# A change to a kernel

A Trainium2 kernel in Tile. Each change is traced through the code before it is run; then its result is given, and at the end why.

## The inputs

From the reference program:

~~~python
kernel_name = 'mk_recurrent_d2_jaxref_r4_4890a3'
~~~

The reference program's inputs, by name, type and shape:

~~~text
L0_attn_x: float32 [4, 1024, 512]
L0_attn_Wqkv: float32 [512, 1536]
L0_attn_bqkv: float32 [1536]
L0_attn_Wout: float32 [512, 512]
L0_attn_bout: float32 [512]
L0_attn_slopes: float32 [16]
L0_ffn_w_fc: float32 [2048, 512]
L0_ffn_w_proj: float32 [512, 2048]
L1_attn_wq: float32 [512, 512]
L1_attn_wk: float32 [512, 512]
L1_attn_wv: float32 [512, 512]
L1_attn_wo: float32 [512, 512]
L1_ffn_wq_gate: int32 [1408, 512]
L1_ffn_s_gate: float32 [1408]
L1_ffn_wq_up: int32 [1408, 512]
L1_ffn_s_up: float32 [1408]
L1_ffn_wq_down: int32 [512, 1408]
L1_ffn_s_down: float32 [512]
~~~

## The kernel

This version passes the check below. Parts that the changes do not touch are left out, as marked.

~~~python
import math
from collections import deque
from contextlib import ExitStack
import numpy as np
import concourse.bass as bass
import concourse.tile as tile
from concourse import mybir
from concourse.masks import make_identity
from concourse._compat import with_exitstack
F32 = mybir.dt.float32
F32R = mybir.dt.float32r
I32 = mybir.dt.int32
AF = mybir.ActivationFunctionType
ALU = mybir.AluOpType
AX = mybir.AxisListType
P = 128
B, N, D = 4, 1024, 512
NT = B * N
H, HD = 16, 32
KD = D // P
NTILE = NT // P
BLK = 512
TPB = BLK // P
NBLK = NT // BLK
FF0 = 2048
FF1 = 1408
NH1 = FF1 // P
QEPS = 1e-6
@with_exitstack
def kernel_body(ctx, tc, ins, out):
    nc = tc.nc
    PSUM = bass.MemoryType.PSUM
    const = ctx.enter_context(tc.tile_pool(name="const", bufs=1))
    dram = ctx.enter_context(tc.tile_pool(name="dram", bufs=1, space=bass.MemoryType.DRAM))
    x_t = ins["x"].rearrange("(t p) d -> t p d", p=P)
    out_t = out.rearrange("(t p) d -> t p d", p=P)
    psum = None
    def big(name):
        return psum.tile([P, 2, 512], F32, tag="big", name=name)
    def acc(name):
        return psum.tile([P, 512], F32, tag="acc", name=name)
    def tr(name):
        return psum.tile([P, 4, P], F32, tag="tr", name=name)
    x1 = dram.tile([NT, D], F32, tag="x1", name="x1")
    x1_t = x1.rearrange("(t p) d -> t p d", p=P)
    s0 = dram.tile([NT, D], F32, tag="s0", name="s0")
    s0_t = s0.rearrange("(t p) d -> t p d", p=P)
    ident = const.tile([P, P], F32, tag="ident", name="ident")
    make_identity(nc, ident)
    ones = const.tile([P, P], F32, tag="ones", name="ones")
    nc.vector.memset(ones, 1.0)
    eps5 = const.tile([P, 1], F32, tag="eps5", name="eps5")
    nc.vector.memset(eps5, 1e-5)
    eps6 = const.tile([P, 1], F32, tag="eps6", name="eps6")
    nc.vector.memset(eps6, 1e-6)
    onesr = const.tile([P, P], F32R, tag="onesr", name="onesr")
    nc.vector.tensor_copy(onesr, ones)
    xpool = ctx.enter_context(tc.tile_pool(name="xn", bufs=2, reuse_waits="tile"))
    def xpair(name):
        return [xpool.tile([P, KD, BLK], F32, tag=f"xp{n}", name=f"{name}_{n}") for n in range(2)]
    layer0 = ctx.enter_context(ExitStack())
    st0 = [const.tile([P, TPB, 4], F32, tag=f"st0_{i}", name=f"st0_{i}") for i in range(NBLK)]
    st1 = const.tile([P, NTILE, 2], F32, tag="st1", name="st1")
    shift = const.tile([P, NTILE], F32, tag="shift", name="shift")
    one_i = const.tile([P, TPB], I32, tag="one_i", name="one_i")
    nc.vector.memset(one_i, 1)
    xnT_d = [dram.tile([KD, P, N], F32, tag=f"xnT{b}", name=f"xnT_d{b}") for b in range(B)]
    def moments(pool, src, dst, name):
        n = src.shape[1] // 512
        bs = pool.tile([P, n, 6], F32, tag=f"bs{n}", name=f"bs_{name}")
        for c in range(n):
            nc.vector.bn_stats(bs[:, c, :], src[:, c * 512 : (c + 1) * 512])
        nc.vector.bn_aggr(dst, bs.rearrange("p c s -> p (c s)"))
    def inv_std(v, eps):
        nc.scalar.activation(v, v, AF.Sqrt, bias=eps)
        nc.vector.reciprocal(v, v)
    def root(v, eps, pool, name):
        n = v.shape[1]
        w = pool.tile([P, 3, n], F32, tag="rw", name=f"rw_{name}")
        bits = pool.tile([P, n], I32, tag="rb", name=f"rb_{name}")
# ... lines 81 to 85 left out
        for it in range(4):
# ... lines 87 to 90 left out
            y = to
    def transpose_to(dst, src, name, on_scalar):
        t = tr(f"tr_{name}")
        for k in range(4):
            nc.tensor.transpose(t[:, k, :], src[:, k * P : (k + 1) * P], ident)
        if on_scalar:
            nc.scalar.copy(dst, t)
        else:
            nc.vector.tensor_copy(dst, t)
    NH0 = FF0 // P
    f0w = layer0.enter_context(tc.tile_pool(name="f0w", bufs=1, reuse_waits="tile"))
    f0s = layer0.enter_context(tc.tile_pool(name="f0s", bufs=2, reuse_waits="tile"))
    wfc = [f0w.tile([P, FF0], F32R, tag=f"wfc{k}", name=f"wfc{k}") for k in range(KD)]
    wpj0 = 10
    wpj = [f0w.tile([P, D], F32R, tag=f"wpj{c}", name=f"wpj{c}") for c in range(wpj0)]
# ... lines 106 to 112 left out
    gam = {n: f0w.tile([P, 4], F32, tag=f"gam_{n}", name=f"gam_{n}") for n in chunks}
    part0 = {n: f0w.tile([P, NH0], F32, tag=f"part_{n}", name=f"part_{n}") for n in chunks}
    def raw0(n, c, use):
        w = f0s.tile([P, D], F32, tag="raw", name=f"raw_{n}{c}_{use}")
        nc.sync.dma_start(out=w, in_=chunks[n][c])
        return w
    def magnitude(n, c):
        nc.vector.tensor_reduce(
            part0[n][:, c : c + 1], raw0(n, c, 0), AX.X, ALU.add, apply_absolute_value=True
        )
    def thresholds(n):
        tot = tr(f"tot_{n}")[:, 0, :]
        nc.tensor.matmul(tot[:, :NH0], lhsT=ones, rhs=part0[n], start=True, stop=True)
        g = gam[n]
        nc.vector.tensor_reduce(g[:, 0:1], tot[:, :NH0], AX.X, ALU.add)
        nc.vector.tensor_scalar(g[:, 0:1], g[:, 0:1], 1.0 / (FF0 * D), None, ALU.mult)
        nc.vector.tensor_scalar(g[:, 1:2], g[:, 0:1], QEPS, 0.5, ALU.add, ALU.mult)
        nc.vector.tensor_scalar(g[:, 2:3], g[:, 1:2], -1.0, None, ALU.mult)
        nc.vector.tensor_scalar(g[:, 3:4], g[:, 0:1], 0.5, None, ALU.mult)
    def ternary(n, c, dst):
        w = raw0(n, c, 1)
        neg = f0s.tile([P, D], F32, tag="neg", name=f"neg_{n}{c}", bufs=1)
        nc.vector.tensor_scalar(neg, w, gam[n][:, 2:3], None, ALU.is_lt)
        nc.vector.scalar_tensor_tensor(dst, w, gam[n][:, 1:2], neg, ALU.is_gt, ALU.subtract)
# ... lines 137 to 151 left out
    with ExitStack() as es:
        psum = es.enter_context(
            tc.tile_pool(name="psum0", bufs=2, space=PSUM, reuse_waits="tile")
        )
        wp = es.enter_context(tc.tile_pool(name="a0w", bufs=1, reuse_waits="tile"))
        p2 = es.enter_context(tc.tile_pool(name="a0", bufs=2, reuse_waits="tile"))
        xt = {}
        def load_x(blk):
            for i in range(TPB):
                t = blk * TPB + i
                xt[t] = p2.tile([P, D], F32, tag="x", name=f"x0_{t}", bufs=4)
                nc.sync.dma_start(out=xt[t], in_=x_t[t])
        load_x(0)
        wqkv = []
        held = [w.rearrange("p k n -> p (k n)") for j in range(2) for w in xpair(f"wqkv{j}")]
# ... lines 167 to 170 left out
        bqk = wp.tile([P, 8], F32, tag="bqk", name="bqk")
# ... lines 172 to 174 left out
        slb = wp.tile([P, H], F32, tag="slb", name="slb")
        nc.sync.dma_start(out=slb, in_=ins["slopes"].partition_broadcast(P))
        slp = wp.tile([P, 4], F32, tag="slp", name="slp")
        nc.sync.dma_start(out=slp, in_=ins["slopes_p"])
        bdmask = wp.tile([P, P], F32, tag="bdmask", name="bdmask")
        nc.sync.dma_start(out=bdmask, in_=ins["c_bdmask"])
        kj = wp.tile([P, 1], F32, tag="kj", name="kj")
# ... lines 182 to 184 left out
        wout = wp.tile([P, KD, D], F32, tag="wout", name="wout")
        nc.sync.dma_start(out=wout, in_=ins["Wout"].rearrange("(k p) n -> p k n", p=P))
        dec = wp.tile([P, H, P], F32, tag="dec", name="dec")
        qdec = held[0][:, 3 * D :].rearrange("p (g i) -> p g i", i=P)
        kdec = wp.tile([P, H], F32, tag="kdec", name="kdec")
        blkdec = wp.tile([P, 4], F32, tag="blkdec", name="blkdec")
        with tc.tile_pool(name="decw", bufs=1) as dp:
            cst = dp.tile([P, 3, P], F32, tag="cst", name="cst")
# ... lines 193 to 204 left out
        state = [wp.tile([P, TPB + 1, P], F32, tag=f"st{g}", name=f"state{g}") for g in range(4)]
        xnTs, vs, oTs = {}, {}, {}
        def moments0(blk):
            st = st0[blk]
            for i in range(TPB):
                t = blk * TPB + i
                moments(p2, xt[t], st[:, i, 0:2], f"a{t}")
            nc.vector.tensor_copy(st[:, :, 2], st[:, :, 1])
            inv_std(st[:, :, 1], eps5)
            nc.vector.tensor_tensor(st[:, :, 3], st[:, :, 1], st[:, :, 1], ALU.mult)
            nc.vector.tensor_tensor(st[:, :, 3], st[:, :, 3], st[:, :, 2], ALU.mult)
            inv_std(st[:, :, 3], eps6)
            nc.vector.tensor_tensor(st[:, :, 3], st[:, :, 3], st[:, :, 1], ALU.mult)
            xnTs[blk] = p2.tile([P, KD, BLK], F32, tag="xnT", name=f"xnT0_{blk}")
        def turn0(blk, i):
            st = st0[blk]
            t = blk * TPB + i
            xn = p2.tile([P, D], F32, tag="xn", name=f"xn0_{t}")
            nc.vector.tensor_scalar(
                xn, xt.pop(t), st[:, i, 0:1], st[:, i, 1:2], ALU.subtract, ALU.mult
            )
            transpose_to(xnTs[blk][:, :, i * P : (i + 1) * P], xn, f"x0_{t}", True)
        def values(blk, i):
            if i == 0:
                vs[blk] = p2.tile([P, TPB, D], F32, tag="v", name=f"v0_{blk}")
            a = acc(f"v0ps_{blk}_{i}")
            for k in range(KD):
                nc.tensor.matmul(
                    a, lhsT=xnTs[blk][:, k, i * P : (i + 1) * P], rhs=wqkv[k][:, 2 * D : 3 * D],
                    start=(k == 0), stop=(k == KD - 1),
                )
            nc.vector.tensor_tensor(vs[blk][:, i, :], a, vb, ALU.add)
        def output(blk, i):
            a = acc(f"wo0_{blk}_{i}")
            for g in range(4):
                nc.tensor.matmul(
                    a, lhsT=oTs[blk, g][:, i * P : (i + 1) * P], rhs=wout[:, g, :],
                    start=(g == 0), stop=(g == 3),
                )
            s = p2.tile([P, D], F32, tag="s", name=f"s0_{blk}_{i}")
            nc.vector.tensor_tensor(s, a, boutb, ALU.add)
            nc.sync.dma_start(out=s0_t[blk * TPB + i], in_=s)
        def project(blk, g):
            nm = f"{blk}_{g}"
            qT = p2.tile([P, BLK], F32, tag="qT", name=f"qT0_{nm}")
            kT = p2.tile([P, BLK], F32, tag="kT", name=f"kT0_{nm}")
# ... lines 251 to 260 left out
            qd = p2.tile([P, TPB, P], F32, tag="qd", name=f"qd0_{nm}")
# ... lines 262 to 266 left out
        def turn_k(blk, g, kT):
# ... lines 268 to 271 left out
            kd = p2.tile([P, TPB, P], F32, tag="kd", name=f"kd0_{nm}", bufs=1)
# ... lines 273 to 301 left out
        def scores(blk, g, qT, kT):
# ... lines 303 to 313 left out
            for pair in range(2):
                pt = p2.tile([P, 2, TPB, P], F32, tag="pt", name=f"pt0_{nm}_{pair}", bufs=3)
# ... lines 316 to 323 left out
        def outs(blk, g, qd, pts):
# ... lines 325 to 342 left out
            oTs[blk, g] = p2.tile([P, BLK], F32, tag="oT", name=f"oT0_{nm}", bufs=6)
            nc.scalar.copy(oTs[blk, g], o)
        es.enter_context(tc.manual_schedule(engines={mybir.EngineType.PE}))
# ... lines 346 to 355 left out
        for n, (blk, g) in enumerate(steps):
# ... lines 357 to 385 left out
    with ExitStack() as es:
        pp = es.enter_context(
            tc.tile_pool(name="psumf0", bufs=1, space=PSUM, reuse_waits="tile")
        )
        p2 = es.enter_context(tc.tile_pool(name="f0", bufs=2, reuse_waits="tile"))
        def tr0(name):
            return pp.tile([P, KD, P], F32, tag="tr", name=name)
        xparts, hparts, sums, mvs, x1s, xnTp = {}, {}, {}, {}, {}, {}
        xparts[0] = xpair("xp_0")
        for c in range(wpj0, NH0):
            wpj.append(p2.tile([P, D], F32R, tag=f"wpj{c}", name=f"wpj{c}", bufs=1))
        rows = p2.tile([P, D], F32, tag="rows", name="rows", bufs=1)
        def prep_in(blk, i):
# ... lines 399 to 402 left out
            if blk:
                x = p2.tile([P, D], F32, tag="x", name=f"x0f_{t}")
            else:
                x = f0s.tile([P, D], F32, tag="raw", name=f"x0f_{t}")
            nc.sync.dma_start(out=x, in_=x_t[t])
            xq = p2.tile([P, D], F32, tag="xn" if blk == 0 and i % 2 else "xq", name=f"xq_{t}")
# ... lines 409 to 412 left out
        def turn_in(blk, i, xq):
            if blk:
                tp = tr0(f"tr_xq_{blk}_{i}")
            else:
                tp = pp.tile([P, D], F32, tag="pj", name=f"tr_xq_{blk}_{i}", bufs=5)
                tp = tp.rearrange("p (k c) -> p k c", c=P)
            for k in range(KD):
                nc.tensor.transpose(tp[:, k, :], xq[:, k * P : (k + 1) * P], ident)
            hi, lo = [a[:, :, i * P : (i + 1) * P] for a in xparts[blk]]
            nc.scalar.copy(hi.bitcast(F32R), tp)
            nc.vector.tensor_tensor(lo.bitcast(F32R), tp, hi, ALU.subtract)
        before = None
        def hidden(blk, c):
            nonlocal before
            xp = xparts[blk]
            a = pp.tile([P, BLK], F32, tag="fc", name=f"fc_{blk}_{c}", bufs=2)
# ... lines 429 to 434 left out
            h = p2.tile([P, BLK], F32, tag="h", name=f"h_{blk}_{c}", bufs=3)
            nc.scalar.activation(h, a, AF.Gelu, scale=gam["fc"][:, 0:1])
            hp = [
                p2.tile([P, BLK], F32R, tag=f"hp{n}", name=f"hp{n}_{blk}_{c}", bufs=10)
# ... lines 439 to 441 left out
            sq = p2.tile([P, BLK], F32, tag="sq", name=f"sq_{blk}_{c}")
            nc.scalar.activation(sq, h, AF.Square)
            nc.vector.tensor_tensor(hp[1], h, hp[0].bitcast(F32), ALU.subtract)
            if c == 0:
                sums[blk] = p2.tile([P, 2, BLK], F32, tag="sums", name=f"sums_{blk}")
# ... lines 447 to 455 left out
        def stats(blk):
# ... lines 457 to 464 left out
            mv = mvs[blk] = p2.tile([P, 4, TPB], F32, tag="mv", name=f"mv_{blk}")
# ... lines 466 to 473 left out
        ds = {}
        def proj(blk, i, c):
            t = blk * TPB + i
            if c == 0:
                ds[i] = pp.tile([P, D], F32, tag="pj", name=f"pj_{t}", bufs=5)
            for n in range(2):
                nc.tensor.matmul(
                    ds[i], lhsT=hparts[blk, c][n][:, i * P : (i + 1) * P], rhs=wpj[c],
                    start=(c == 0 and n == 0), stop=(c == NH0 - 1 and n == 1),
                )
        def gate(blk, i):
            t = blk * TPB + i
            mv = mvs[blk]
            last = blk == NBLK - 1 and i >= 2
            x = p2.tile([P, D], F32, tag="x" if last else "xr", name=f"x0r_{t}")
            nc.sync.dma_start(out=x, in_=x_t[t])
            s = p2.tile([P, D], F32, tag="xq" if last else "s", name=f"s0_{t}")
            nc.sync.dma_start(out=s, in_=s0_t[t])
            sc = mv[:, 3, i : i + 1]
            y = p2.tile([P, D], F32, tag="y", name=f"y0_{t}")
            nc.vector.scalar_tensor_tensor(y, rows, mv[:, 0, i : i + 1], ds.pop(i), ALU.mult, ALU.add)
            th = x1s[t] = p2.tile([P, D], F32, tag="th", name=f"th0_{t}", bufs=5)
            nc.scalar.activation(th, y, AF.Tanh, scale=sc)
            nc.vector.scalar_tensor_tensor(th, th, 1.0, y, ALU.add, ALU.mult)
            nc.vector.scalar_tensor_tensor(th, th, sc, s, ALU.mult, ALU.mult)
            nc.gpsimd.tensor_tensor(th, th, x, ALU.add)
            nc.sync.dma_start(out=x1_t[t], in_=th)
            moments(p2, th, st1[:, t, :], f"c{t}")
        def norm1(blk):
            ts = slice(blk * TPB, (blk + 1) * TPB)
            root(st1[:, ts, 1], 1e-5, p2, f"n{blk}")
            nc.vector.scalar_tensor_tensor(
                shift[:, ts], st1[:, ts, 0], -1.0, st1[:, ts, 1], ALU.mult, ALU.mult
            )
        def turn_out(blk, i):
            t = blk * TPB + i
            if i == 0:
                xnTp[blk] = p2.tile([P, KD, BLK], F32, tag="xnTp", name=f"xnTp_{blk}", bufs=1)
            xn = p2.tile([P, D], F32, tag="xn", name=f"xn1_{t}")
# ... lines 513 to 525 left out
        es.enter_context(tc.manual_schedule(engines={mybir.EngineType.PE}))
# ... lines 527 to 529 left out
        for g in range(NH0 * NBLK + 2 + 2 * TPB):
# ... lines 531 to 550 left out
            if blk and c % 2 and c < 2 * TPB:
                gate(blk - 1, c // 2)
            if blk and (c == 12 or (blk == NBLK and c == 9)):
                norm1(blk - 1)
            if pending and c % 3 == 0:
                pending()
                pending = None
            if 0 < blk < NBLK and c >= 14:
                turn_out(blk - 1, c - 14)
            if blk >= 2 and c in (0, 2):
                turn_out(blk - 2, 2 + c // 2)
    layer0.close()
    s1 = dram.tile([NT, D], F32, tag="s1", name="s1")
    s1_t = s1.rearrange("(t p) d -> t p d", p=P)
    with ExitStack() as es:
        pp = es.enter_context(
            tc.tile_pool(name="psuma", bufs=1, space=PSUM, reuse_waits="tile")
        )
        w0 = es.enter_context(tc.tile_pool(name="a1w", bufs=1, reuse_waits="tile"))
        wp = es.enter_context(tc.tile_pool(name="a1c", bufs=1, reuse_waits="tile"))
        p2 = es.enter_context(tc.tile_pool(name="a1", bufs=2, reuse_waits="tile"))
        def ring(name):
            return pp.tile([P, 2, 512], F32, tag="ring", name=name, bufs=3)
        def acc1(name):
            return pp.tile([P, 512], F32, tag="acc1", name=name)
        TB = N // P
        QKS = 1.0 / math.sqrt(HD)
        W, xnTs, heads = {}, {}, {}
        def load1(b):
            xnTs[b] = xpair(f"xnT1_{b}")
            for h in range(2):
                load = nc.sync.dma_start(
                    out=xnTs[b][h],
                    in_=xnT_d[b].rearrange("k p n -> p k n")[:, :, h * BLK : (h + 1) * BLK],
                )
                if b:
                    tc.keep_in_program_order(load)
        for n in ("wk", "wq", "wv", "wo"):
            W[n] = w0.tile([P, KD, D], F32, tag=n, name=n)
# ... lines 590 to 594 left out
        cs = w0.tile([P, 2, N], F32, tag="cs", name="cs")
# ... lines 596 to 598 left out
        second = wp.tile([P, 1], F32, tag="second", name="second")
        nc.sync.dma_start(out=second, in_=ins["c_second"])
        partner = []
        for i in range(2):
            m2 = wp.tile([P, TPB, P], F32, tag=f"m2_{i}", name=f"m2_{i}")
            nc.vector.memset(m2, 0.0)
            twice.append(m2)
            rr = wp.tile([P, 512], F32, tag=f"rr_{i}", name=f"rr_{i}")
            nc.vector.memset(rr, 0.0)
            partner.append(rr)
        def cols4(out, lhsT, rhs, start, stop):
            for r0 in range(0, P, HD):
                nc.tensor.matmul(
                    out[r0 : r0 + HD, :], lhsT=lhsT[:, r0 : r0 + HD], rhs=rhs,
                    start=start, stop=stop,
                )
        def late(i):
            t = NTILE - TPB + i
            x = p2.tile([P, D], F32, tag="x", name=f"x1_{t}", bufs=1)
            nc.sync.dma_start(out=x, in_=x1_t[t])
            xn = p2.tile([P, D], F32, tag="xn", name=f"xn1_{t}", bufs=1)
            nc.scalar.activation(
                xn, x, AF.Identity, bias=shift[:, t : t + 1], scale=st1[:, t, 1:2]
            )
            return xn
        def late_turn(i, xn):
            cols = slice((TB - TPB + i) * P, (TB - TPB + i + 1) * P)
            tp = acc1(f"tr_x1_l{i}").rearrange("p (k c) -> p k c", c=P)
            for k in range(KD):
                nc.tensor.transpose(tp[:, k, :], xn[:, k * P : (k + 1) * P], ident)
            xt = p2.tile([P, KD, P], F32, tag="xt", name=f"xt_l{i}", bufs=1)
            nc.scalar.copy(xt, tp)
            nc.sync.dma_start(out=xnT_d[B - 1].rearrange("k p n -> p k n")[:, :, cols], in_=xt)
        def heads_in(b, g, bank):
            nm = f"{b}_{g}"
            v = p2.tile([P, TB, P], F32, tag="v", name=f"v1_{nm}", bufs=3)
            kT = p2.tile([P, N], F32, tag="wkT", name=f"wkT1_{nm}", bufs=3)
            qT = p2.tile([P, N], F32, tag="wqT", name=f"wqT1_{nm}", bufs=3)
            heads[b, g] = v, kT, qT
            def turned(n, dst, half):
# ... lines 639 to 649 left out
                raw = p2.tile([P, 512], F32, tag="raw", name=f"raw_{n}_{nm}_{half}")
# ... lines 651 to 678 left out
            ]
        def total(z, part, kb, n):
            for h in range(4):
                nc.tensor.matmul(
                    z[h * HD : (h + 1) * HD, :], lhsT=ones[:, :HD], rhs=part[:, h, :],
                    start=(kb == 0), stop=(kb == n - 1),
                )
        def divide(u, yr, z):
            b, g, qh = u
            zs = p2.tile([P, 512], F32, tag="zs", name=f"zs_{b}_{g}_{qh}", bufs=1)
            nc.scalar.copy(zs, z)
            yT = p2.tile([P, 512], F32, tag=f"yT{qh}", name=f"yT_{b}_{g}_{qh}", bufs=5 + qh)
            for c in range(TPB):
                cols = slice(c * P, (c + 1) * P)
                nc.vector.reciprocal(zs[:, cols], zs[:, cols])
            nc.gpsimd.tensor_tensor(yT, yr, zs, ALU.mult)
            yTs[b][g, qh] = yT
        def wo_out(b, qh, yT, bank):
            def chain(i):
                a = bank(f"wo1_{b}_{i}")
                c0 = (i % TPB) * P
                for g in range(4):
                    for j in range(2):
                        cols = slice(j * 256, (j + 1) * 256)
                        cols4(
                            a[:, cols], yT[g, qh][:, c0 : c0 + P], W["wo"][:, g, cols],
                            g == 0 and j == 0, g == 3 and j == 1,
                        )
                        if g < 3 or j == 0:
                            yield
                so = p2.tile([P, D], F32, tag="so", name=f"so_{b}_{i}")
                nc.scalar.copy(so, a)
                nc.sync.dma_start(out=s1_t[b * TB + i], in_=so)
                yield
            return [chain(i) for i in range(qh * TPB, (qh + 1) * TPB)]
        spots = 0
        def spread(name):
            nonlocal spots
            spots += 1
            return ring(name)[:, 0, :] if spots % 2 else acc1(name)
        def advance(parts):
            nonlocal chain
            for _ in range(parts):
                if chain is not None:
                    next(chain)
# ... lines 724 to 736 left out
        def turn_max(u):
            tp = acc1(f"tr_m_{u}")
            for i in range(TPB):
                nc.tensor.transpose(tp[:, i * P : (i + 1) * P], twice[u % 2][:, i, :], ident)
            mf = p2.tile([P, 512], F32, tag="mf", name=f"mf_{u}", bufs=1)
            nc.scalar.copy(mf, tp)
            mh = p2.tile([P, 512], F32R, tag="mh", name=f"mh_{u}", bufs=1)
            nc.scalar.copy(mh, mf)
            mTs[u] = p2.tile([P, 512], F32R, tag="mT", name=f"mT_{u}")
            nc.vector.scalar_tensor_tensor(
                mTs[u], mh.bitcast(F32), second, mf, ALU.mult, ALU.add
            )
        def expo(u, kb, pT):
            b, g, qh = units[u]
            _, kT, qT = heads[b, g]
            sks = [ring(f"sk_{u}_{kb}_{pair}") for pair in range(2)]
            for h in range(4):
                r = slice(h * HD, (h + 1) * HD)
                nc.tensor.matmul(
                    sks[h // 2][:, h % 2, :], lhsT=kT[r, kb * P : (kb + 1) * P],
                    rhs=qT[r, qh * 512 : (qh + 1) * 512], start=True, stop=False,
                )
            for h in range(4):
                r = slice(h * HD, h * HD + 2)
                nc.tensor.matmul(
                    sks[h // 2][:, h % 2, :], lhsT=onesr[r, :], rhs=mTs[u][r, :],
                    start=False, stop=True,
                )
            for pair in range(2):
                nc.scalar.activation(
                    pT[:, 2 * pair : 2 * pair + 2, :], sks[pair], AF.Exp, scale=QKS
                )
        def weigh(u, kb, pT, y):
            v = heads[units[u][0], units[u][1]][0]
            for h in range(4):
                r = slice(h * HD, (h + 1) * HD)
                nc.tensor.matmul(
                    y[r, :], lhsT=v[:, kb, r], rhs=pT[:, h, :],
                    start=(kb == 0), stop=(kb == TB - 1),
                )
        es.enter_context(tc.manual_schedule(engines={mybir.EngineType.PE}))
        units = [(b, g, qh) for b in range(B) for g in range(4) for qh in range(2)]
        nu, LAG = len(units), TB + 2
        yTs = {b: {} for b in range(B)}
        chain = None
        for c in heads_in(0, 0, spread):
            chain = c
            advance(8)
        must, spare = deque(), deque()
        mx, mTs, pTs, ys, parts, lates, soon = {}, {}, {}, {}, {}, {}, {}
        for s in range(TB * nu + LAG + 1):
            e = s - LAG
            if s % (2 * TB) == 0 and s < TB * nu:
                assert not must
                n = s // (2 * TB) + 1
# ... lines 792 to 808 left out
            if s < TB * nu:
                u, j = divmod(s, TB)
                if j == 0:
                    mx[u] = p2.tile([P, TPB, 4, 2], F32, tag="mx", name=f"mx_{u}")
                for pair in range(2):
                    top(u, j, pair, mx[u])
                if j == TB - 1:
                    m2 = twice[u % 2].rearrange("p q (h c) -> p q h c", c=HD)
                    for c in range(2):
                        nc.vector.tensor_reduce(m2[:, :, :, c], mx[u], AX.X, ALU.max, negate=True)
                    del mx[u]
            if 1 <= e <= TB * nu:
                u, kb = divmod(e - 1, TB)
                if kb == 0:
                    ys[u] = pp.tile([P, 512], F32, tag="y", name=f"y_{u}")
                weigh(u, kb, pTs[e - 1], ys[u])
                if u == nu - 1:
                    if kb == 0:
                        z_last = acc1("z_last")
                    total(z_last, pTs[e - 1], kb, TB)
                pTs.pop(e - 2, None)
                if kb == TB - 1:
                    yr = p2.tile([P, 512], F32, tag="yr", name=f"yr_{u}", bufs=1)
                    nc.scalar.copy(yr, ys[u])
                    ys[u] = yr
                    if u == nu - 1:
                        divide(units[u], yr, z_last)
            held = 0
            if s % TB == 0 and 0 < s <= TB * nu:
                turn_max(s // TB - 1)
            elif s % TB == 4 and 0 <= s // TB - 2 < nu - 1:
                u = s // TB - 2
                z = ring(f"z_{u}")[:, 0, :] if s >= TB * nu else acc1(f"z_{u}")
                total(z, parts.pop(u), 0, 1)
                divide(units[u], ys.pop(u), z)
                b, g, qh = units[u]
                if g == 3:
                    soon[s + 4] = b, qh, yTs[b]
            elif s in lates:
                late_turn(*lates.pop(s))
            else:
                held = 1
                advance(1)
            if 0 <= e < TB * nu:
                u, kb = divmod(e, TB)
                pT = pTs[e] = p2.tile([P, 4, 512], F32, tag="pT", name=f"pT_{e}", bufs=3)
                expo(u, kb, pT)
                if u == nu - 1:
                    pass
                elif kb == 1:
                    parts[u] = p2.tile([P, 4, 512], F32, tag="part", name=f"part_{u}")
                    nc.gpsimd.tensor_tensor(parts[u], pTs[e - 1], pT, ALU.add)
                elif kb:
                    nc.gpsimd.tensor_tensor(parts[u], parts[u], pT, ALU.add)
            advance(4 - held)
        for new in [*soon.values(), (*units[-1][::2], yTs[B - 1])]:
            spare.extend(wo_out(*new, spread))
        for chain in spare:
            advance(8)
    def ffn1_slots():
        pp = es1.enter_context(
            tc.tile_pool(name="psumf1", bufs=1, space=PSUM, reuse_waits="tile")
        )
        wp = es1.enter_context(tc.tile_pool(name="f1w", bufs=1, reuse_waits="tile"))
        p2 = es1.enter_context(tc.tile_pool(name="f1", bufs=2, reuse_waits="tile"))
        es1.enter_context(tc.manual_schedule(engines={mybir.EngineType.PE}))
        def prep2(blk):
            b, h = divmod(blk, 2)
            xs = p2.tile([P, KD, BLK], F32, tag="xs", name=f"xs_{blk}", bufs=1)
            xp = [a.bitcast(F32R) for a in xpair(f"xp1_{blk}")]
            for k in range(KD):
                nc.sync.dma_start(out=xs[:, k, :], in_=xnT_d[b][k, :, h * BLK : (h + 1) * BLK])
                nc.scalar.copy(xp[0][:, k, :], xs[:, k, :])
                nc.vector.tensor_tensor(
                    xp[1][:, k, :], xs[:, k, :], xp[0][:, k, :].bitcast(F32), ALU.subtract
                )
            return xp
        ws = {}
        def weight(n, c):
            q = p2.tile([P, KD, P], I32, tag="wint", name=f"{n}_int{c}", bufs=4)
            if n == "down":
                src = ins["wq_downT"][c * P : (c + 1) * P, :].rearrange("p (k n) -> p k n", n=P)
            else:
                src = ins[f"wq_{n}T"][:, c * P : (c + 1) * P].rearrange("(k p) n -> p k n", p=P)
            nc.sync.dma_start(out=q, in_=src)
            w = ws[n, c] = wp.tile([P, KD, P], F32R, tag=f"{n}{c}", name=f"w{n}{c}")
            nc.vector.tensor_scalar(w, q, -128.0, None, ALU.add)
        xp = prep2(0)
        sg = wp.tile([P, NH1], F32, tag="sg", name="sg")
        nc.sync.dma_start(out=sg, in_=ins["s_gate"])
        su = wp.tile([P, NH1], F32, tag="su", name="su")
        nc.sync.dma_start(out=su, in_=ins["s_up"])
        for c in range(NH1 + 2):
            for n, d in (("gate", c), ("up", c), ("down", c - 2)):
                if 0 <= d < NH1:
                    weight(n, d)
        sdb = wp.tile([P, D], F32, tag="sdb", name="sdb")
        nc.sync.dma_start(out=sdb, in_=ins["s_down"].partition_broadcast(P))
        sg2 = wp.tile([P, NH1], F32, tag="sg2", name="sg2")
        nc.vector.tensor_scalar(sg2, sg, 0.5, None, ALU.mult)
        sgu = wp.tile([P, NH1], F32, tag="sgu", name="sgu")
        nc.vector.tensor_tensor(sgu, sg2, su, ALU.mult)
        hparts, ds = {}, {}
        def gated(blk, c, xp):
            gu = []
            for n in ("gate", "up"):
                a = pp.tile([P, BLK], F32, tag="gu", name=f"{n}_{blk}_{c}", bufs=3)
                for k in range(KD):
                    for m in range(2):
                        nc.tensor.matmul(
                            a, lhsT=ws[n, c][:, k, :], rhs=xp[m][:, k, :],
                            start=(k == 0 and m == 0), stop=(k == KD - 1 and m == 1),
                        )
                gu.append(a)
            h = p2.tile([P, BLK], F32, tag="h", name=f"h1_{blk}_{c}", bufs=3)
            nc.scalar.activation(h, gu[0], AF.Tanh, scale=sg2[:, c : c + 1])
            nc.vector.scalar_tensor_tensor(h, h, 1.0, gu[0], ALU.add, ALU.mult)
            nc.vector.scalar_tensor_tensor(h, h, sgu[:, c : c + 1], gu[1], ALU.mult, ALU.mult)
            hp = [
                p2.tile([P, BLK], F32R, tag=f"hp{n}", name=f"hp1{n}_{blk}_{c}", bufs=10)
                for n in range(2)
            ]
            nc.scalar.copy(hp[0], h)
            nc.vector.tensor_tensor(hp[1], h, hp[0].bitcast(F32), ALU.subtract)
            hparts[blk, c] = hp
        def down(blk, i, c):
            if c == 0:
                ds[i] = pp.tile([P, D], F32, tag="dn", name=f"dn_{blk}_{i}", bufs=5)
            w = ws["down", c].rearrange("p k n -> p (k n)")
            for n in range(2):
                nc.tensor.matmul(
                    ds[i], lhsT=hparts[blk, c][n][:, i * P : (i + 1) * P], rhs=w,
                    start=(c == 0 and n == 0), stop=(c == NH1 - 1 and n == 1),
                )
        def gate(blk, i):
            t = blk * TPB + i
            s = p2.tile([P, D], F32, tag="s", name=f"s1_{t}")
            nc.sync.dma_start(out=s, in_=s1_t[t])
            x = p2.tile([P, D], F32, tag="x", name=f"x2_{t}")
            nc.sync.dma_start(out=x, in_=x1_t[t])
            z = p2.tile([P, D], F32, tag="z", name=f"z1_{t}")
            nc.vector.tensor_tensor(z, ds.pop(i), sdb, ALU.mult)
            th = p2.tile([P, D], F32, tag="th", name=f"th1_{t}")
            nc.scalar.activation(th, z, AF.Tanh, scale=0.5)
            nc.vector.scalar_tensor_tensor(th, th, 1.0, z, ALU.add, ALU.mult)
            nc.vector.scalar_tensor_tensor(th, th, 0.5, s, ALU.mult, ALU.mult)
            nc.gpsimd.tensor_tensor(th, th, x, ALU.add)
            nc.sync.dma_start(out=out_t[t], in_=th)
        order = [(n, c) for n in ("gate", "up", "down") for c in range(NH1)]
        most = const.tile([P, len(order)], F32, tag="most", name="most")
        for g in range(NH1 * NBLK + 2 + 2 * TPB):
            blk, c = divmod(g, NH1)
            if blk < NBLK:
                gated(blk, c, xp)
                if c == 5 and blk + 1 < NBLK:
                    nxt = prep2(blk + 1)
                if c == NH1 - 1:
                    xp = nxt
            for i in range(TPB):
                q = g - 2 - 2 * i
                if 0 <= q < NH1 * NBLK:
                    down(q // NH1, i, q % NH1)
                    if q % NH1 == NH1 - 1:
                        gate(q // NH1, i)
            m = g - 2 * NH1
            if 0 <= m < len(order):
                nc.vector.tensor_reduce(
                    most[:, m : m + 1], ws[order[m]].bitcast(F32), AX.XY, ALU.max,
                    apply_absolute_value=True,
                )
            if m == len(order):
                over = const.tile([P, 1], F32, tag="over", name="over")
                nc.vector.tensor_reduce(over, most, AX.X, ALU.max)
            if m == len(order) + 2:
                tot = pp.tile([P, BLK], F32, tag="gu", name="tr_over", bufs=3)[0:1, :P]
                nc.tensor.transpose(tot, over, ident)
                top = const.tile([1, 1], F32, tag="top", name="top")
                nc.vector.tensor_reduce(top, tot, AX.X, ALU.max)
                nc.vector.tensor_scalar(top, top, 4095.5, None, ALU.is_gt)
                again = const.tile([1, 1], I32, tag="again", name="again")
                nc.vector.tensor_copy(again, top)
        return again
    def ffn1_whole():
        nonlocal psum
        psum = es1.enter_context(
            tc.tile_pool(name="psum1w", bufs=2, space=PSUM, reuse_waits="tile")
        )
        wp = es1.enter_context(tc.tile_pool(name="f1ww", bufs=1, reuse_waits="tile"))
        p2 = es1.enter_context(tc.tile_pool(name="f1wp", bufs=2, reuse_waits="tile"))
        sg = wp.tile([P, NH1], F32, tag="sg", name="sgw")
        nc.sync.dma_start(out=sg, in_=ins["s_gate"])
        su = wp.tile([P, NH1], F32, tag="su", name="suw")
        nc.sync.dma_start(out=su, in_=ins["s_up"])
        sdb = wp.tile([P, D], F32, tag="sdb", name="sdbw")
        nc.sync.dma_start(out=sdb, in_=ins["s_down"].partition_broadcast(P))
        sg2 = wp.tile([P, NH1], F32, tag="sg2", name="sg2w")
        nc.vector.tensor_scalar(sg2, sg, 0.5, None, ALU.mult)
        sgu = wp.tile([P, NH1], F32, tag="sgu", name="sguw")
        nc.vector.tensor_tensor(sgu, sg2, su, ALU.mult)
        wg, wu, wd = [], [], []
        def weight(n, c, src, lst):
            q = p2.tile([P, KD, P], I32, tag="wint", name=f"{n}_int{c}w", bufs=4)
            nc.sync.dma_start(out=q, in_=src)
            w = wp.tile([P, KD, P], F32, tag=f"w{n}{c}", name=f"w{n}{c}w")
            nc.vector.tensor_scalar(w, q, -128.0, None, ALU.add)
            lst.append(w)
# ... lines 1015 to 1023 left out
        def prep2(blk):
            for i in range(TPB):
                t = blk * TPB + i
                x2[t] = p2.tile([P, D], F32, tag="x", name=f"x2_{t}w", bufs=8)
                nc.sync.dma_start(out=x2[t], in_=x1_t[t])
            xnT = p2.tile([P, KD, BLK], F32, tag="xnT", name=f"xnT2_{blk}w")
            for i in range(TPB):
                t = blk * TPB + i
                xn = p2.tile([P, D], F32, tag="xn", name=f"xn2_{t}w")
                nc.gpsimd.tensor_scalar(
                    xn, x2[t], st1[:, t, 0:1], st1[:, t, 1:2], ALU.subtract, ALU.mult
                )
                tp = tr(f"tr_x2_{t}w")
                for k in range(KD):
                    nc.tensor.transpose(tp[:, k, :], xn[:, k * P : (k + 1) * P], ident)
                nc.scalar.copy(xnT[:, :, i * P : (i + 1) * P], tp)
            return xnT
        def gated(blk, xnT):
            hs = []
            for c in range(NH1):
                gu = big(f"gu_{blk}_{c}w")
                for n, w in enumerate((wg, wu)):
                    for k in range(KD):
                        nc.tensor.matmul(
                            gu[:, n, :], lhsT=w[c][:, k, :], rhs=xnT[:, k, :],
                            start=(k == 0), stop=(k == KD - 1),
                        )
                h = p2.tile([P, BLK], F32, tag="h", name=f"h1_{blk}_{c}w", bufs=13)
                nc.scalar.activation(h, gu[:, 0, :], AF.Tanh, scale=sg2[:, c : c + 1])
                nc.vector.scalar_tensor_tensor(h, h, 1.0, gu[:, 0, :], ALU.add, ALU.mult)
                nc.vector.scalar_tensor_tensor(
                    h, h, sgu[:, c : c + 1], gu[:, 1, :], ALU.mult, ALU.mult
                )
                hs.append(h)
            return hs
        def down(blk, hs):
            for i in range(TPB):
                t = blk * TPB + i
                s = p2.tile([P, D], F32, tag="s", name=f"s1_{t}w")
                nc.sync.dma_start(out=s, in_=s1_t[t])
                d = acc(f"dn_{t}w")
                for c in range(NH1):
                    nc.tensor.matmul(
                        d, lhsT=hs[c][:, i * P : (i + 1) * P], rhs=wd[c],
                        start=(c == 0), stop=(c == NH1 - 1),
                    )
                z = p2.tile([P, D], F32, tag="z", name=f"z1_{t}w")
                nc.vector.tensor_tensor(z, d, sdb, ALU.mult)
                th = p2.tile([P, D], F32, tag="th", name=f"th1_{t}w")
                nc.scalar.activation(th, z, AF.Tanh, scale=0.5)
                nc.vector.scalar_tensor_tensor(th, th, 1.0, z, ALU.add, ALU.mult)
                nc.vector.scalar_tensor_tensor(th, th, 0.5, s, ALU.mult, ALU.mult)
                nc.gpsimd.tensor_tensor(th, th, x2.pop(t), ALU.add)
                nc.sync.dma_start(out=out_t[t], in_=th)
        xnT = prep2(0)
        for blk in range(NBLK):
            hs = gated(blk, xnT)
            if blk + 1 < NBLK:
                xnT = prep2(blk + 1)
            down(blk, hs)
    with ExitStack() as es1:
        again = ffn1_slots()
    again = nc.values_load(again[0:1, 0:1], min_val=0, max_val=1)
    with tc.If(again > 0):
        with ExitStack() as es1:
            ffn1_whole()
def _constants():
# ... lines 1091 to 1114 left out
):
# ... lines 1116 to 1143 left out
    arrays, ins = {}, {}
    for name, v in given.items():
        v = np.ascontiguousarray(v)
        arrays[f"in_{name}"] = v
        ins[name] = nc.dram_tensor(
            f"in_{name}", v.shape, mybir.dt.from_np(v.dtype), kind="ExternalInput"
        ).ap()
    out = nc.dram_tensor("out", (NT, D), F32, kind="ExternalOutput").ap()
# ... lines 1152 to 1156 left out
~~~

## The check

Each version is built for the chip and then run in the instruction-level simulator with its race detector on. The run must end, and the outputs must be finite and agree with the reference within bounds. A version can fail by a data race, a semaphore race, a deadlock, NaN or inf, wrong values, a read of memory that it has not written, or a refusal by the build. The simulator fills memory that was never written with NaN and refuses most reads of bytes that still belong to an earlier tile. Tile gives a tile its slot at its first write; tiles of one tag take their slots in the order in which the code first writes them, while other ready work may be reordered; a deadlock over slots is found when the kernel is built. The race detector takes semaphore waits and drains, with what follows from them, as order. Queue order serves between TensorE's matmuls and transposes, except in the row-tile case below; on another engine it does not order a compute instruction's write after an earlier compute instruction's read, whatever the distance. It also counts as data races, when nothing orders them, two engines on one PSUM bank and 32-partition quadrant, reads included; two matmuls from different row tiles of one tiling mode into one bank and quadrant; and two Pool instructions in which different Q7 cores both read or both write the same 16 partitions, the cores being counted from each operand's start partition. A wait on an engine's compute instruction covers its earlier compute instructions. Most reads of SBUF or PSUM bytes last written under another tensor's name are refused, padding included.

## Change 1, to the kernel above

~~~diff
--- before.py
+++ after.py
@@ -562,11 +562,46 @@
     layer0.close()
     s1 = dram.tile([NT, D], F32, tag="s1", name="s1")
     s1_t = s1.rearrange("(t p) d -> t p d", p=P)
+    es1 = ExitStack()
+    w0 = es1.enter_context(tc.tile_pool(name="a1w", bufs=1, reuse_waits="tile"))
+    needed = []
+    for c in range(NH1 + 2):
+        needed += [
+            (n, d) for n, d in (("gate", c), ("up", c), ("down", c - 2)) if 0 <= d < NH1
+        ]
+    quads = ["wk", "wq", "wv", "cs", "wo"]
+    fours, ws = {}, {}
+    def weight(stage, pool):
+        m = len(ws)
+        n, c = needed[m]
+        q = stage(f"{n}_int{c}").bitcast(I32).rearrange("p (k n) -> p k n", n=P)
+        if n == "down":
+            src = ins["wq_downT"][c * P : (c + 1) * P, :].rearrange("p (k n) -> p k n", n=P)
+        else:
+            src = ins[f"wq_{n}T"][:, c * P : (c + 1) * P].rearrange("(k p) n -> p k n", p=P)
+        load = nc.sync.dma_start(out=q, in_=src)
+        j = m // 4
+        if j not in fours:
+            tag = quads[j] if j < len(quads) else f"wf{j}"
+            fours[j] = pool.tile([P, KD, D], F32, tag=tag, name=f"wf{j}")
+        w = ws[n, c] = fours[j][:, m % 4, :].bitcast(F32R).rearrange("p (k n) -> p k n", n=P)
+        nc.vector.tensor_scalar(w, q, -128.0, None, ALU.add)
+        return load
+    def parts1(blk, stage):
+        b, h = divmod(blk, 2)
+        xp = [a.bitcast(F32R) for a in xpair(f"xp1_{blk}")]
+        for k in range(KD):
+            xs = stage(f"xs_{blk}_{k}")
+            nc.sync.dma_start(out=xs, in_=xnT_d[b][k, :, h * BLK : (h + 1) * BLK])
+            nc.scalar.copy(xp[0][:, k, :], xs)
+            nc.vector.tensor_tensor(
+                xp[1][:, k, :], xs, xp[0][:, k, :].bitcast(F32), ALU.subtract
+            )
+        return xp
     with ExitStack() as es:
         pp = es.enter_context(
             tc.tile_pool(name="psuma", bufs=1, space=PSUM, reuse_waits="tile")
         )
-        w0 = es.enter_context(tc.tile_pool(name="a1w", bufs=1, reuse_waits="tile"))
         wp = es.enter_context(tc.tile_pool(name="a1c", bufs=1, reuse_waits="tile"))
         p2 = es.enter_context(tc.tile_pool(name="a1", bufs=2, reuse_waits="tile"))
         def ring(name):
@@ -774,6 +809,20 @@
                     y[r, :], lhsT=v[:, kb, r], rhs=pT[:, h, :],
                     start=(kb == 0), stop=(kb == TB - 1),
                 )
+        def exps(e):
+            if not 0 <= e < TB * nu:
+                return
+            u, kb = divmod(e, TB)
+            pT = pTs[e] = p2.tile([P, 4, 512], F32, tag="pT", name=f"pT_{e}", bufs=3)
+            expo(u, kb, pT)
+            k0, add = (TB // 2, nc.vector) if u == nu - 1 else (0, nc.gpsimd)
+            if kb == k0 + 1:
+                parts[u] = p2.tile([P, 4, 512], F32, tag="part", name=f"part_{u}")
+                add.tensor_tensor(parts[u], pTs[e - 1], pT, ALU.add)
+            elif kb > k0:
+                add.tensor_tensor(parts[u], parts[u], pT, ALU.add)
+        def raw1(name):
+            return p2.tile([P, 512], F32, tag="raw", name=name)
         es.enter_context(tc.manual_schedule(engines={mybir.EngineType.PE}))
         units = [(b, g, qh) for b in range(B) for g in range(4) for qh in range(2)]
         nu, LAG = len(units), TB + 2
@@ -817,6 +866,9 @@
                     for c in range(2):
                         nc.vector.tensor_reduce(m2[:, :, :, c], mx[u], AX.X, ALU.max, negate=True)
                     del mx[u]
+            late_exp = s >= TB * nu
+            if late_exp:
+                exps(e)
             if 1 <= e <= TB * nu:
                 u, kb = divmod(e - 1, TB)
                 if kb == 0:
@@ -825,23 +877,22 @@
                 if u == nu - 1:
                     if kb == 0:
                         z_last = acc1("z_last")
-                    total(z_last, pTs[e - 1], kb, TB)
+                    if kb < TB // 2:
+                        total(z_last, pTs[e - 1], kb, TB)
                 pTs.pop(e - 2, None)
                 if kb == TB - 1:
                     yr = p2.tile([P, 512], F32, tag="yr", name=f"yr_{u}", bufs=1)
                     nc.scalar.copy(yr, ys[u])
                     ys[u] = yr
-                    if u == nu - 1:
-                        divide(units[u], yr, z_last)
             held = 0
+            zu = (s - (6 if s >= TB * nu else 4)) // TB - 2
             if s % TB == 0 and 0 < s <= TB * nu:
                 turn_max(s // TB - 1)
-            elif s % TB == 4 and 0 <= s // TB - 2 < nu - 1:
-                u = s // TB - 2
-                z = ring(f"z_{u}")[:, 0, :] if s >= TB * nu else acc1(f"z_{u}")
-                total(z, parts.pop(u), 0, 1)
-                divide(units[u], ys.pop(u), z)
-                b, g, qh = units[u]
+            elif s % TB == (6 if s >= TB * nu else 4) and 0 <= zu < nu - 1:
+                z = ring(f"z_{zu}")[:, 0, :] if s >= TB * nu else acc1(f"z_{zu}")
+                total(z, parts.pop(zu), 0, 1)
+                divide(units[zu], ys.pop(zu), z)
+                b, g, qh = units[zu]
                 if g == 3:
                     soon[s + 4] = b, qh, yTs[b]
             elif s in lates:
@@ -849,21 +900,20 @@
             else:
                 held = 1
                 advance(1)
-            if 0 <= e < TB * nu:
-                u, kb = divmod(e, TB)
-                pT = pTs[e] = p2.tile([P, 4, 512], F32, tag="pT", name=f"pT_{e}", bufs=3)
-                expo(u, kb, pT)
-                if u == nu - 1:
-                    pass
-                elif kb == 1:
-                    parts[u] = p2.tile([P, 4, 512], F32, tag="part", name=f"part_{u}")
-                    nc.gpsimd.tensor_tensor(parts[u], pTs[e - 1], pT, ALU.add)
-                elif kb:
-                    nc.gpsimd.tensor_tensor(parts[u], parts[u], pT, ALU.add)
+            if not late_exp:
+                exps(e)
             advance(4 - held)
-        for new in [*soon.values(), (*units[-1][::2], yTs[B - 1])]:
+            if s >= TB * (nu - 2) and s < TB * nu:
+                tc.keep_in_program_order(weight(raw1, w0))
+        soon = [*soon.values()]
+        for new in soon:
             spare.extend(wo_out(*new, spread))
         for chain in spare:
+            advance(8)
+        total(z_last, parts.pop(nu - 1), TB - 1, TB)
+        divide(units[-1], ys.pop(nu - 1), z_last)
+        xp1 = parts1(0, raw1)
+        for chain in wo_out(*units[-1][::2], yTs[B - 1], spread):
             advance(8)
     def ffn1_slots():
         pp = es1.enter_context(
@@ -872,36 +922,15 @@
         wp = es1.enter_context(tc.tile_pool(name="f1w", bufs=1, reuse_waits="tile"))
         p2 = es1.enter_context(tc.tile_pool(name="f1", bufs=2, reuse_waits="tile"))
         es1.enter_context(tc.manual_schedule(engines={mybir.EngineType.PE}))
-        def prep2(blk):
-            b, h = divmod(blk, 2)
-            xs = p2.tile([P, KD, BLK], F32, tag="xs", name=f"xs_{blk}", bufs=1)
-            xp = [a.bitcast(F32R) for a in xpair(f"xp1_{blk}")]
-            for k in range(KD):
-                nc.sync.dma_start(out=xs[:, k, :], in_=xnT_d[b][k, :, h * BLK : (h + 1) * BLK])
-                nc.scalar.copy(xp[0][:, k, :], xs[:, k, :])
-                nc.vector.tensor_tensor(
-                    xp[1][:, k, :], xs[:, k, :], xp[0][:, k, :].bitcast(F32), ALU.subtract
-                )
-            return xp
-        ws = {}
-        def weight(n, c):
-            q = p2.tile([P, KD, P], I32, tag="wint", name=f"{n}_int{c}", bufs=4)
-            if n == "down":
-                src = ins["wq_downT"][c * P : (c + 1) * P, :].rearrange("p (k n) -> p k n", n=P)
-            else:
-                src = ins[f"wq_{n}T"][:, c * P : (c + 1) * P].rearrange("(k p) n -> p k n", p=P)
-            nc.sync.dma_start(out=q, in_=src)
-            w = ws[n, c] = wp.tile([P, KD, P], F32R, tag=f"{n}{c}", name=f"w{n}{c}")
-            nc.vector.tensor_scalar(w, q, -128.0, None, ALU.add)
-        xp = prep2(0)
+        def stage(name):
+            return p2.tile([P, 512], F32, tag="stage", name=name, bufs=6)
+        xp = xp1
         sg = wp.tile([P, NH1], F32, tag="sg", name="sg")
         nc.sync.dma_start(out=sg, in_=ins["s_gate"])
         su = wp.tile([P, NH1], F32, tag="su", name="su")
         nc.sync.dma_start(out=su, in_=ins["s_up"])
-        for c in range(NH1 + 2):
-            for n, d in (("gate", c), ("up", c), ("down", c - 2)):
-                if 0 <= d < NH1:
-                    weight(n, d)
+        while len(ws) < len(needed):
+            weight(stage, w0 if len(ws) < 4 * len(quads) else wp)
         sdb = wp.tile([P, D], F32, tag="sdb", name="sdb")
         nc.sync.dma_start(out=sdb, in_=ins["s_down"].partition_broadcast(P))
         sg2 = wp.tile([P, NH1], F32, tag="sg2", name="sg2")
@@ -942,18 +971,22 @@
                 )
         def gate(blk, i):
             t = blk * TPB + i
-            s = p2.tile([P, D], F32, tag="s", name=f"s1_{t}")
+            s = p2.tile([P, D], F32, tag="s", name=f"s1_{t}", bufs=4)
             nc.sync.dma_start(out=s, in_=s1_t[t])
-            x = p2.tile([P, D], F32, tag="x", name=f"x2_{t}")
+            x = p2.tile([P, D], F32, tag="x", name=f"x2_{t}", bufs=4)
             nc.sync.dma_start(out=x, in_=x1_t[t])
-            z = p2.tile([P, D], F32, tag="z", name=f"z1_{t}")
-            nc.vector.tensor_tensor(z, ds.pop(i), sdb, ALU.mult)
-            th = p2.tile([P, D], F32, tag="th", name=f"th1_{t}")
-            nc.scalar.activation(th, z, AF.Tanh, scale=0.5)
-            nc.vector.scalar_tensor_tensor(th, th, 1.0, z, ALU.add, ALU.mult)
-            nc.vector.scalar_tensor_tensor(th, th, 0.5, s, ALU.mult, ALU.mult)
-            nc.gpsimd.tensor_tensor(th, th, x, ALU.add)
-            nc.sync.dma_start(out=out_t[t], in_=th)
+            z = p2.tile([P, D], F32, tag="z", name=f"z1_{t}", bufs=4)
+            th = p2.tile([P, D], F32, tag="th", name=f"th1_{t}", bufs=4)
+            d = ds.pop(i)
+            last = t == NTILE - 1
+            for h in range(2 if last else 1):
+                c = slice(h * D // 2, (h + 1) * D // 2) if last else slice(0, D)
+                nc.vector.tensor_tensor(z[:, c], d[:, c], sdb[:, c], ALU.mult)
+                nc.scalar.activation(th[:, c], z[:, c], AF.Tanh, scale=0.5)
+                nc.vector.scalar_tensor_tensor(th[:, c], th[:, c], 1.0, z[:, c], ALU.add, ALU.mult)
+                nc.vector.scalar_tensor_tensor(th[:, c], th[:, c], 0.5, s[:, c], ALU.mult, ALU.mult)
+                (nc.vector if last else nc.gpsimd).tensor_tensor(th[:, c], th[:, c], x[:, c], ALU.add)
+                nc.sync.dma_start(out=out_t[t][:, c], in_=th[:, c])
         order = [(n, c) for n in ("gate", "up", "down") for c in range(NH1)]
         most = const.tile([P, len(order)], F32, tag="most", name="most")
         for g in range(NH1 * NBLK + 2 + 2 * TPB):
@@ -961,7 +994,7 @@
             if blk < NBLK:
                 gated(blk, c, xp)
                 if c == 5 and blk + 1 < NBLK:
-                    nxt = prep2(blk + 1)
+                    nxt = parts1(blk + 1, stage)
                 if c == NH1 - 1:
                     xp = nxt
             for i in range(TPB):
@@ -1081,7 +1114,7 @@
             if blk + 1 < NBLK:
                 xnT = prep2(blk + 1)
             down(blk, hs)
-    with ExitStack() as es1:
+    with es1:
         again = ffn1_slots()
     again = nc.values_load(again[0:1, 0:1], min_val=0, max_val=1)
     with tc.If(again > 0):
~~~

### Trace

1. The diff, in order.
- Pool `a1w` moves from `es` to a new `es1`, so it outlives attention. `weight(stage, pool)` packs four chunks into each [P,4,512] tile, under tags wk, wq, wv, cs, wo, then `wf5..wf8`. `parts1` replaces `prep2`.
- `exps(e)` takes over the exp block. Unit 31 now forms `parts[31]` on VectorE for kb 4..7. `raw1` reuses tag `raw`.
- For s ≥ 256, `exps` precedes `weigh`, and the z step moves from s%8==4 to s%8==6.
- `z_last` takes only kb 0..3 in the loop. Its divide moves after the loop, behind the `spare` chains.
- 16 weights load at s 240..255, and `parts1(0, raw1)` runs at the end of attention.
- `ffn1_slots` loads the other 17 weights. Its gate tags go to bufs=4, and its last tile is halved.

2. Space in the FFN phase, in KiB.
- `a1w`: 5 × 8 = 40. `f1w`: chunks 20..32 are 13, so 4 tiles = 32, plus `sdb` 2 and small scalars.
- `f1`: stage 12, h 6, hp0 and hp1 40, s/x/z/th 32, together 90. `xn`: 2 × 2 × 8 = 32. `const` is about 3.
- The sum is near 199 against 208. It fits with more than 5 to spare.

3. Are the reused weight slots free? With TB=8 and nu=32 the loads run for s=240..255. That gives m=0..15 and j=0..3, so tags wk, wq, wv, cs. At s=240 `assert not must` holds, and units 30 and 31 use heads[3,3], already the last pair. How the last head chain ends is in left-out lines. `wo` is reused only for m=16..19 in `ffn1_slots`, after every `wo_out`. Sizes match: cs is [P,2,1024] and the new tile [P,4,512], both 8 KiB.

4. Are the new views legal and written? `q` is an int32 view of a [P,512] fp32 tile, filled by DMA and read under the same tile name. `w` is an F32R view written by VectorE and read as F32R by `gated` and `down`. Chunk m%4 is a contiguous 512-element run, so `"p k n -> p (k n)"` holds. `while len(ws) < len(needed)` covers m=16..32, all 33 keys. Each is written before its `gated`, `down` or `most` read.

5. `pT` with bufs=3 after the reorder. At s=258, e=248 takes the slot of pT_245. `weigh` of 245 was issued at s=256, ahead of `expo(248)` on TensorE, and the Pool add of 245 is earlier too. pTs[e-1] is still in the dict when kb==k0+1. No cycle arises here.

6. The sum for unit 31. `kb < TB // 2` puts kb 0..3 into `z_last` with start at kb 0. `parts[31]` starts at kb 5 as pT_252 + pT_253 and then adds kb 6 and 7. The final `total(z_last, parts.pop(nu - 1), TB - 1, TB)` has start=False and stop=True. All eight blocks are counted once, so the arithmetic is right.

7. The z step. For u=29, s=252 still uses 4. For u=30, s=262 satisfies s%8==6 and (262-6)//8-2=30. It uses `ring`, and `parts[30]` is present. g==3 there, so `soon[266]` is set.

8. Lifetime of `z_last`. PSUM pool `psuma` has bufs=1. Ring is 3 × 2 banks, `acc1` is 1 and `y` is 1, which makes eight banks, so `acc1` has exactly one slot. `z_last = acc1("z_last")` is first written at s=259 (e-1=248). Before the change its last reader, `nc.scalar.copy(zs, z)` in `divide`, was traced at s=266, ahead of the post-loop chains. Now both its last matmuls and that copy come after `for chain in spare: advance(8)`.

9. Does anything between s=259 and the late `total` ask for `acc1`? `turn_max(31)` is at s=256, earlier. z_30 takes ring. After the loop, `spare.extend(wo_out(*new, spread))` makes four chains per entry, each calling `spread` at its first step: `return ring(name)[:, 0, :] if spots % 2 else acc1(name)`. Spots alternate, so of four consecutive chains two take `acc1`, whatever the parity.

10. Is `soon` non-empty at that point? The only late entry is unit 30 (b=3, qh=0), keyed 266. The lines that take entries from `soon`, and the bank they pass, are left out. The old code set the same entry at 264, while `z_last` was still accumulating through s=266, and its post-loop list names `*soon.values()` expressly. If the loop consumed it with an `acc1` bank, the old program would have asked for the held slot in the middle of accumulation. The printed shape therefore suits an entry left over for the post-loop `spread`. Consumption in the loop with ring banks is the one reading that escapes.

11. Follow it with the entry left over. An `acc1` chain, say wo1_3_5, has its first matmul on TensorE under `manual_schedule`, ahead of `total(z_last, ...)` in program order. That matmul needs the slot of `z_last`. The slot is released after `copy(zs, z_last)`, which needs the final `total`, which sits behind the waiting matmul on the same engine. The cycle closes, and no other slot of that tag exists.

12. Remaining places. `xpair("xp1_0")` takes the slots of an older xnT pair, already consumed. `raw` with two slots rotates between DMA and its VectorE or ScalarE readers. The halved last gate tile uses matching slices, and its [P,256] PSUM operand is a single tensor input. `with es1:` closes the pools before `ffn1_whole` opens its own. No fault turns up in these.

13. Weighing. The sums, views and space hold. The moved `total`/`divide` leaves `z_last` open in the only `acc1` slot across chains that alternate onto `acc1`. With the unit 30 entry left over, as the printed list suggests, the slot wait is circular on every schedule and would be found at build. The doubt lies in the unseen consumption of `soon`. The forecast is a deadlock.

Verdict before the run: it deadlocks (chance of passing: 21 in 100).

### Result

The version deadlocked.

~~~text
DeadlockException: Deadlock detected!
Tile wo1_3_1_22742 (needed by I-22743, InstMatmult from kernel.py::646) is waiting for a slot of tag 'acc1' of pool 'psuma' (bufs=1); all of that tag's slots are held by z_last_22564.
If the tiles on a line above must be live at the same time, raise bufs= for their tag or give some of them another tag.
  line 1185, in kernel: with tile.TileContext(nc) as tc:
~~~

## Trying a fix

Step 11 found this fault. The message shows it on `wo1_3_1`, not the example name `wo1_3_5`: its 'acc1' request finds the only slot held by `z_last`, whose closing `total` and `divide` follow on TensorE. `spread` must avoid `acc1` while `z_last` is open.

~~~diff
--- before.py
+++ after.py
@@ -748,8 +748,9 @@
             return [chain(i) for i in range(qh * TPB, (qh + 1) * TPB)]
         spots = 0
+        z_open = False
         def spread(name):
             nonlocal spots
             spots += 1
-            return ring(name)[:, 0, :] if spots % 2 else acc1(name)
+            return ring(name)[:, 0, :] if z_open or spots % 2 else acc1(name)
         def advance(parts):
             nonlocal chain
@@ -878,4 +879,5 @@
                     if kb == 0:
                         z_last = acc1("z_last")
+                        z_open = True
                     if kb < TB // 2:
                         total(z_last, pTs[e - 1], kb, TB)
@@ -913,4 +915,5 @@
         total(z_last, parts.pop(nu - 1), TB - 1, TB)
         divide(units[-1], ys.pop(nu - 1), z_last)
+        z_open = False
         xp1 = parts1(0, raw1)
         for chain in wo_out(*units[-1][::2], yTs[B - 1], spread):
~~~

While `z_last` is open, every bank from `spread` is a ring slot, released by its own `so` copy; the last chains may use `acc1` again after `divide`. The late `total` and `divide` keep their place, and no space is added. The remaining risk is a fault hidden by the deadlock, chiefly a reused `a1w` slot or `xp` slot whose readers lie in left-out lines, or a race in the FFN phase. A pass is more likely than not. Chance of passing: 80 in 100.

The patched version passed the check.

The run confirms that keeping `spread` off `acc1` while `z_last` is open removes the deadlock; the patched version was not run on a chip. The patch cures the fault for the check and gives up only the alternation onto `acc1` in that span. One phrase is false: "`total` and `divide` follow on TensorE" holds for `total` alone. The copy in `divide` is `nc.scalar.copy(zs, z)`, on ScalarE.

## Why change 1 failed

The deciding rule is that a slot stays held until its tile's last accesses are done. It is Tile's, and it shows in the message. TensorE under `manual_schedule` keeps the order of the code, so a matmul that waits for the slot also holds back the `total` that would free it. The earlier kernel was protected because it ran `divide(units[u], yr, z_last)` inside the loop, before any post-loop chain.

On a chip. The build stops while the instructions are being ordered, so no program exists and nothing reaches a chip.

The trace in hindsight. Steps 8, 9 and 11 decided it. Step 11 picks a wrong example, "say wo1_3_5". The late entry is unit 30 with qh 0, so `range(qh * TPB, (qh + 1) * TPB)` gives indices 0 to 3; index 5 belongs to the last unit's chains, built after the divide. Step 10 inferred from the old list that the entry in `soon` survives the loop, since the consuming lines are left out. The message rules out the escape it named, ring banks for all these chains. It does not by itself show where the entry was taken, and the patched version passes without settling that, because the flag sits in `spread` itself. The other numbers that decide recount correctly: s=259 for the first write, 262 for z_30, 266 for the new key.

To carry over. When a change moves the last read of a tile past other work, check whether that work asks for a slot of the same tag, also through a helper that alternates tags, and whether the tile's last accesses must wait for that work, as they do behind it on an engine held to program order.
